# A change to a kernel

A Trainium2 kernel in raw Bass. Each change is traced through the code before it is run; then its result is given, and at the end why.

## The inputs

From the reference program:

~~~python
kernel_name = 'mk_seq_preln_d2_jaxref_r8_59c7b7'
~~~

The reference program's inputs, by name, type and shape:

~~~text
L0_attn_hidden_states: float32 [16, 512, 128]
L0_attn_Wq: float32 [128, 128]
L0_attn_Wk: float32 [128, 128]
L0_attn_Wv: float32 [128, 128]
L0_attn_Wo: float32 [128, 128]
L0_attn_norm_w: float32 [16]
L0_ffn_gate_w: float32 [16, 128]
L0_ffn_gate_bias: float32 [16]
L0_ffn_Wg: float32 [16, 64, 128]
L0_ffn_Wu: float32 [16, 64, 128]
L0_ffn_Wd: float32 [16, 128, 64]
L0_ffn_Ws_g: float32 [128, 128]
L0_ffn_Ws_u: float32 [128, 128]
L0_ffn_Ws_d: float32 [128, 128]
L1_attn_W_in: float32 [128, 4096]
L1_attn_W_ba: float32 [128, 32]
L1_attn_conv_w: float32 [3072, 1, 4]
L1_attn_dt_bias: float32 [16]
L1_attn_A_log: float32 [16]
L1_attn_norm_w: float32 [64]
L1_attn_W_o: float32 [1024, 128]
L1_ffn_in_proj_w: float32 [384, 128]
L1_ffn_in_proj_b: float32 [384]
L1_ffn_out_proj_w: float32 [128, 128]
L1_ffn_out_proj_b: float32 [128]
L1_ffn_ln1_g: float32 [128]
L1_ffn_ln1_b: float32 [128]
L1_ffn_ln2_g: float32 [128]
L1_ffn_ln2_b: float32 [128]
L1_ffn_wg: float32 [128, 8]
L1_ffn_w1: float32 [8, 128, 512]
L1_ffn_b1: float32 [8, 512]
L1_ffn_w2: float32 [8, 512, 128]
L1_ffn_b2: float32 [8, 128]
~~~

## The kernel

This version passes the check below. Parts that the changes do not touch are left out, as marked.

~~~python
from contextlib import ExitStack
import concourse.bass as bass
from concourse import mybir
F32 = mybir.dt.float32
ALU = mybir.AluOpType
ACT = mybir.ActivationFunctionType
AX_X = mybir.AxisListType.X
P = 128
D = 128
NSEQ, SEQ = 16, 512
NT = NSEQ * SEQ // P
LN_EPS = 1e-5
def semaphores(nc, ctx, phase):
    made = {}
    def sem(name):
        if name not in made:
            made[name] = nc.alloc_semaphore(name=f"{phase}_{name}")
        return made[name]
# ... lines 19 to 30 left out
def load_seq(x, s):
    return x[bass.ds(s * SEQ, SEQ), :].rearrange("(c p) d -> p c d", p=P)
# ... lines 33 to 37 left out
def linear_attention_phase(nc, x_in, x_out, wq_t, wk_t, wv_t, wo_t, norm_w):
# ... lines 39 to 43 left out
    with ExitStack() as ctx:
        def sb(name, shape):
            return ctx.enter_context(nc.sbuf_tensor("a_" + name, shape, F32))
        sem = semaphores(nc, ctx, "a")
# ... lines 48 to 66 left out
        on = sb("on", [P, NC * H, HD])
# ... lines 68 to 223 left out
        def _(dve):
# ... lines 225 to 251 left out
            def chunks(s, link, ahead=None):
                for c in range(NC):
                    half = (c % 2) * 2 * P
                    if ahead is not None and c == 1:
                        norm_sums(ahead, link)
                    if ahead is not None and c == 2:
# ... lines 258 to 299 left out
            first, _ = chain(dve, sem("first"), 0)
            norm_sums(0, first)
# ... lines 302 to 316 left out
def expert_phase(nc, x_in, x_out, gate_t, gate_bias, wg_t, wu_t, wd_t, wsg_t, wsu_t, wsd_t):
# ... lines 318 to 323 left out
    with ExitStack() as ctx:
        def sb(name, shape):
            return ctx.enter_context(nc.sbuf_tensor("b_" + name, shape, F32))
        sem = semaphores(nc, ctx, "b")
# ... lines 328 to 489 left out
        def _(dve):
# ... lines 491 to 550 left out
            def channels(s, link, ahead=None):
                for b in range(NB + 1):
                    if ahead is not None and b == 2:
                        norm_sums(ahead, link)
                    if ahead is not None and b == 4:
# ... lines 556 to 576 left out
            first, _ = chain(dve, sem("first"), 0)
            norm_sums(0, first)
            norm(0)
            route(0, first)
# ... lines 581 to 592 left out
CH = 64
NCH = SEQ // CH
NPAIR = NSEQ // 2
NSTEP = NPAIR * NCH
LEAD = 2
DH, DHD, DJ = 16, 64, 8
TAPS = 4
CHT = CH + TAPS - 1
GATES = 4 * DH
def pair_rows(x, p, b, q, n):
    return x[bass.ds(p * (2 * SEQ) + (b * SEQ + q * n * CH), n * CH), :].rearrange("(c t) d -> t c d", t=CH)
def gate_phase(nc, x_in, h_t, gates, decays, w_ba, dt_bias, a_log):
# ... lines 605 to 608 left out
    with ExitStack() as ctx:
        def sb(name, shape):
            return ctx.enter_context(nc.sbuf_tensor("g_" + name, shape, F32))
        sem = semaphores(nc, ctx, "g")
# ... lines 613 to 615 left out
        after = sb("after", [P, 2, CH])
# ... lines 617 to 642 left out
        def units(engine, iteration, first):
            for v in range(first, 2):
                iteration(0, v)
            with engine.Fori(1, NPAIR - 2) as p:
                for q in range(2):
                    iteration(p, q)
            for p in (NPAIR - 2, NPAIR - 1):
                for q in range(2):
                    iteration(p, q)
# ... lines 652 to 657 left out
        def _(sp):
            def hold(s, value):
                if not isinstance(value, int) or value > 0:
                    sp.wait_ge(s, value)
                    sp.sem_inc(sem("passed_sp"))
# ... lines 663 to 667 left out
            def iteration(p, q):
                v = 2 * p + q
                if have(p, q + 3):
                    hold(sem("h_ready"), v + 2)
                    for b in range(2):
                        sp.dma_start(xt[64 * b:64 * b + 64, (q + 3) % 2, :, :],
                                     pair_rows(x_in, p + (q + 3) // 2, b, (q + 3) % 2, NC))\
                          .then_inc(sem(f"x_loaded{(q + 3) % 2}"), 16)
                if have(p, q + 1):
                    hold(sem("hT_ready"), v + 2)
                    half = (q + 1) % 2
                    first = TAPS - 1 + half * NC * CH
                    for b in range(2):
                        sp.dma_start(h_t[:, bass.ds(2 * (p + (q + 1) // 2) + b, 1), first:first + NC * CH]
                                     .rearrange("d o (c t) -> d (o c) t", t=CH), hT[:, half, :, b, :])\
                          .then_inc(sem(f"hT_stored{half}"), 16)
                if have(p, q):
                    hold(sem("gates_ready"), v + 1)
                    sp.dma_start(gates[bass.ds(p * NCH + q * NC, NC), :, :].rearrange("c p f -> p c f"),
                                 out[:, q % 2, :, :, :].rearrange("p c a h -> p c (a h)"))\
                      .then_inc(sem(f"gates_stored{q % 2}"), 16)
                    hold(sem("masked"), NC * v + NC)
                    sp.dma_start(decays[bass.ds(p * NCH + q * NC, NC), :, :].rearrange("c p f -> p c f"),
                                 dec[:, q % 2, :, :, :].rearrange("p c h t -> p c (h t)"))\
                      .then_inc(sem(f"dec_stored{q % 2}"), 16)
            units(sp, iteration, -3)
# ... lines 694 to 699 left out
        def _(pool):
# ... lines 701 to 717 left out
            def iteration(p, q):
                v = 2 * p + q
                if have(p, q + 2):
                    pool.wait_ge(sem("var_ready"), v + 3)
                    pool.tensor_tensor(rstd[:, :], ve[:, :], mhalf[:, :], ALU.pow).then_inc(sem("rstd_ready"), 1)
            units(pool, iteration, -2)
        @block.scalar
        def _(act):
            act.wait_ge(sem("alog_ready"), 1)
            act.activation(neg_a[:, :], alog[:, :], ACT.Exp).then_inc(sem("a_ready"), 1)
            def iteration(p, q):
                v = 2 * p + q
                now, then = have(p, q), have(p, q + 1)
                def decay(c):
                    act.wait_ge(sem("exponents"), NC * v + c + 1)
                    act.activation(dec[:, q % 2, c, :, :].rearrange("p h t -> p (h t)"),
                                   pe_[:, c % 2, :, :].rearrange("p m e -> p (m e)"), ACT.Exp).then_inc(sem("decays"), 1)
                if now:
                    wait(act, sem(f"dec_stored{q % 2}"), 16 * p)
                    decay(0)
                if then:
                    half = (q + 1) % 2
                    act.wait_ge(sem("h_turned"), v + 2)
                    wait(act, sem(f"hT_stored{half}"), 32 * (p + (q + 1) // 2))
                    act.activation(hT[:, half, :, :, :].rearrange("p c b t -> p (c b t)"), ps[0][:, :], ACT.Copy)\
                       .then_inc(sem("hT_ready"), 1)
                if now:
                    decay(1)
                    act.wait_ge(sem("sums_ready"), v + 1)
                    wait(act, sem(f"gates_stored{q % 2}"), 16 * p)
                    act.activation(out[:, q % 2, :, 1, :], ps[2][:, 0:NC * DH].rearrange("p (c h) -> p c h", c=NC), ACT.Exp)
                    act.activation(out[:, q % 2, :, 2, :],
                                   ps[2][:, NC * DH:2 * NC * DH].rearrange("p (c h) -> p c h", c=NC), ACT.Exp)
                    for b in range(2):
                        last = act.activation(out[:, q % 2, :, 3, b * DJ:(b + 1) * DJ],
                                              ps[3][:, b * NC * DJ:(b + 1) * NC * DJ].rearrange("p (c j) -> p c j", c=NC),
                                              ACT.Exp)
                    last.then_inc(sem("gates_ready"), 1)
                if then:
                    act.wait_ge(sem("ba_ready"), v + 2)
                    act.activation(eb[:, :, :], ps[1][:, 0:NC * 2 * DH].rearrange("p (c e) -> p c e", c=NC)[:, :, 0:DH],
                                   ACT.Exp, scale=-1.0).then_inc(sem("eb_ready"), 1)
                if now:
                    decay(2)
                if then:
                    act.wait_ge(sem("aa_ready"), v + 2)
                    act.activation(ea[:, :, :], aa[:, :, :], ACT.Exp, scale=-1.0).then_inc(sem("ea_ready"), 1)
                    act.wait_ge(sem("ea_ready"), v + 2)
                    act.activation(la[:, :, :], ea[:, :, :], ACT.Ln, bias=1.0).then_inc(sem("la_ready"), 1)
                if now:
                    decay(3)
            units(act, iteration, -1)
        @block.tensor
        def _(pe):
# ... lines 772 to 774 left out
            def iteration(p, q):
                v = 2 * p + q
                now, then = have(p, q), have(p, q + 1)
                def exponents(c):
                    pe.wait_ge(sem("gu_ready"), NC * v + c + 1)
                    wait(pe, sem("decays"), NC * v + c - 1)
                    for m in range(2):
                        last = pe.matmul(pe_[:, c % 2, m, :], after[:, :, :].rearrange("p b s -> p (b s)"),
                                         gu[:, c % 2, m * DH // 2:(m + 1) * DH // 2, :].rearrange("p h t -> p (h t)"),
                                         start=True, stop=True)
                    last.then_inc(sem("exponents"), 1)
                if now:
                    exponents(0)
                if then:
                    pe.wait_ge(sem("h_ready"), v + 2)
                    wait(pe, sem("hT_ready"), v + 1)
                    for c in range(NC):
                        last = pe.transpose(ps[0][:, c * P:(c + 1) * P], h[:, c, :], ident[:, :])
                    last.then_inc(sem("h_turned"), 1)
                if now:
                    exponents(1)
                    wait(pe, sem("gates_ready"), v)
                    flat = gg[:, :, :].rearrange("p c h -> p (c h)")
                    pe.matmul(ps[2][:, 0:NC * DH], upto[:, :, :].rearrange("p b t -> p (b t)"), flat, start=True, stop=True)
                    pe.matmul(ps[2][:, NC * DH:2 * NC * DH], after[:, :, :].rearrange("p b t -> p (b t)"), flat,
                              start=True, stop=True)
                    for g in range(2):
                        for b in range(2):
                            last = pe.matmul(ps[3][64 * g:64 * g + 64, b * NC * DJ:(b + 1) * NC * DJ],
                                             of_seq[:, :, :].rearrange("p b t -> p t b")[:, :, b],
                                             gg[:, :, :].rearrange("p c (j g) -> p c j g", g=2)[:, :, :, g],
                                             start=True, stop=True)
                    last.then_inc(sem("sums_ready"), 1)
                if then:
                    pe.wait_ge(sem("hT_ready"), v + 2)
                    wait(pe, sem("aa_ready"), v + 1)
                    for c in range(NC):
                        last = pe.matmul(ps[1][:, c * 2 * DH:(c + 1) * 2 * DH],
                                         hT[:, (q + 1) % 2, c, :, :].rearrange("p b t -> p (b t)"),
                                         wba[:, :], start=True, stop=True)
                    last.then_inc(sem("ba_ready"), 1)
                if now:
                    exponents(2)
                    exponents(3)
            units(pe, iteration, -1)
        @block.vector
        def _(dve):
# ... lines 822 to 827 left out
            made = {"first": 0, "dve": 0, "last": 0}
            def iteration(p, q):
                v = 2 * p + q
                now, then, far = have(p, q), have(p, q + 1), have(p, q + 2)
                part = "dve" if not isinstance(p, int) else "first" if v < 2 else "last"
# ... lines 833 to 895 left out
            units(dve, iteration, -2)
            assert made["dve"] == DVE_LINKS, made
SB = 16
NBLK = P // SB
def delta_phase(nc, x_in, x_out, h_t, gates, decays, a_blocks, t_blocks, w_in, conv_t, norm_w, w_o):
    KV = DH * DHD
    HH = DH // 2
    HB = CH // 2
# ... lines 904 to 908 left out
    CONV_LEAD = 5
# ... lines 910 to 913 left out
    LAST = NSTEP - 1
    DVE_LINKS = 109
    with ExitStack() as ctx:
        def sb(name, shape):
            return ctx.enter_context(nc.sbuf_tensor("d_" + name, shape, F32))
        sem = semaphores(nc, ctx, "d")
# ... lines 920 to 947 left out
        cc = sb("cc", [P, DH])
        wr = sb("wr", [P, DH])
        dd = sb("dd", [P, 2, DH, CH])
        at = sb("at", [P, 2, DH, CH])
        qk = sb("qk", [P, 2, DH, CH])
        ablk = sb("ablk", [P, SB, SB])
        tblk = sb("tblk", [P, 2, SB, SB])
        one = sb("one", [P, SB, SB])
        prod = sb("prod", [P, SB, SB])
        ti = sb("ti", [P, DH, HB + SB])
        tt = sb("tt", [P, DH, CH])
        w4 = sb("w4", [P, DH, HB])
        w5 = sb("w5", [P, DH, HB])
        state = sb("state", [P, 2, DJ, DHD])
        r = sb("r", [P, KV])
        y = sb("y", [P, KV])
        o = sb("o", [P, KV])
        yT = sb("yT", [P, DJ, P])
        ms = sb("ms", [P, DH])
        f = sb("f", [P, DH])
        pa = ctx.enter_context(nc.psum_tensor("d_pa", [P, 4, 512], F32))
        pb = ctx.enter_context(nc.psum_tensor("d_pb", [P, 2, 512], F32))
        pc = ctx.enter_context(nc.psum_tensor("d_pc", [P, 2, 512], F32))
        A, B = 0, 2
        cwb = r
        def rows_of(b, u=None):
            return slice(64 * b, 64 * b + 64) if u is None else slice(64 * b + HB * u, 64 * b + HB * u + HB)
        def pair_of(g):
            return slice(64 * g, 64 * g + 64)
        def heads(t):
            return t.rearrange("p (h d) -> p h d", d=DHD)
        def half(m):
            return slice(HH * m, HH * m + HH)
        def cols(m):
            return slice(512 * m, 512 * m + 512)
        def spread(t, n=DHD):
            return t.unsqueeze(2).to_broadcast([t.shape[0], t.shape[1], n])
        def by_head(t):
            return t.rearrange("p g (j d) -> p j g d", d=DHD)
        def by_group(t):
            return t.rearrange("p (j g d) -> p j g d", g=2, d=DHD)
        def flat_state(t):
            return t[:, :, :, :].rearrange("p b j d -> p (b j) d")
        def two(t, slot):
            return t[:, slot:slot + 2, :].rearrange("p a c -> p (a c)")
        def tokens_of(u):
            return (u // QS) % 2, u % QS
        def keys(u, rows, j, b):
            n, here = tokens_of(u)
            return kq[rows, n, j, 0, here, b, :]
        def queries(u, rows, j, b):
            n, here = tokens_of(u)
            return kq[rows, n, j, 1, here, b, :]
        def raw(e):
            return pc if e == 1 else pa[:, A:A + 2, :]
        def conv_block(u, e):
            n = CB * ((u + 1) % QS) + e
            kind, j = n // DJ, n % DJ
            return kind, j, DJ * (1 - kind) + j, ((u + 1) // QS + 1) % 2
        def steps(engine, iteration):
            for u in range(-CONV_LEAD, 1):
                iteration(0, u)
            with engine.Fori(0, NPAIR - 1) as p:
                for u in range(1, NCH + 1):
                    iteration(p, u)
            for u in range(1, NCH + 1):
                iteration(NPAIR - 1, u)
        def have(p, u):
            s = NCH * p + u if isinstance(p, int) else u
            return s >= 0 and (not isinstance(p, int) or s <= LAST)
        def have_conv(p, u):
            return not isinstance(p, int) or (NCH * p + u + 1) // QS + 1 < NQ
        def wait(engine, s, value):
            if not isinstance(value, int) or value > 0:
                engine.wait_ge(s, value)
        def turns(p, u):
            return CB * (NCH * p + u + CONV_LEAD)
        def ready_kq(p, u, kinds=2):
            return 2 * DJ * ((NCH // QS) * p + u // QS) + DJ * kinds
        def carries(p, u):
            return (NCH - 1) * (p + u // NCH) + u % NCH
        def keeps(p, u):
            return (NCH - 1) * (p + u // NCH) + min(u % NCH + 1, NCH - 1)
        def carried(u):
            return u % NCH != 0
        def kept(u):
            return u % NCH != NCH - 1
        block = ctx.enter_context(nc.Block())
        WEIGHTS = 16 * 5
        X_AHEAD = 1
        @block.sync
        def _(sp):
            def hold(s, value):
                if not isinstance(value, int) or value > 0:
                    sp.wait_ge(s, value)
                    sp.sem_inc(sem("passed_sp"))
            def load_quad(n, pair):
                sp.dma_start(hq[:, n, :, :], h_t[:, bass.ds(2 * pair, 2), n * QT:n * QT + QH])\
                  .then_inc(sem(f"h_loaded{n}"), 16)
            def load_gates(slot, s):
                sp.dma_start(gt[:, slot, :, :].rearrange("p a h -> p (a h)"),
                             gates[bass.ds(s, 1), :, :].rearrange("o p f -> p (o f)"))\
                  .then_inc(sem(f"gates_loaded{slot}"), 16)
            def load_decays(slot, s):
                sp.dma_start(dd[:, slot, :, :].rearrange("p h t -> p (h t)"),
                             decays[bass.ds(s, 1), :, :].rearrange("o p f -> p (o f)"))\
                  .then_inc(sem(f"dd_loaded{slot}"), 16)
            for t in range(TAPS):
                sp.dma_start(crow[t * 2 * DJ:(t + 1) * 2 * DJ, :], conv_t[t, 0:2 * KV].rearrange("(b p) -> b p", p=P))\
                  .then_inc(sem("coefficients"), 16)
            load_quad(0, 0)
            sp.dma_start(wqk[:, :], w_in[:, 0:2 * KV]).then_inc(sem("wqk"), 16)
            load_quad(1, 0)
            for s in range(4):
                load_gates(s, s)
            for s in range(2):
                load_decays(s, s)
            sp.dma_start(wv[:, TAPS - 1, :], w_in[:, 2 * KV:3 * KV]).then_inc(sem("weights"), 16)
            sp.dma_start(wz[:, :], w_in[:, 3 * KV:4 * KV]).then_inc(sem("weights"), 16)
            sp.dma_start(wo[:, :, :], w_o.rearrange("(j m) d -> m j d", m=P)).then_inc(sem("weights"), 16)
            for g in range(2):
                sp.dma_start(nw[64 * g:64 * g + 64, :], norm_w.rearrange("(m o) -> m o", o=1)).then_inc(sem("weights"), 16)
            for t in range(TAPS):
                if t:
                    sp.wait_ge(sem("tap_scaled"), t)
                sp.dma_start(cwb[:, :], conv_t[t, 2 * KV:3 * KV].partition_broadcast(P)).then_inc(sem("filter"), 16)
            sp.wait_ge(sem("constants"), 1)
            sp.sem_inc(sem("stored"), 32)
            def iteration(p, u):
                i = NCH * p + u
                if have(p, u + 1):
                    hold(sem("at_ready"), 2 * (i + 1) + 2)
                    for n in range(NBLK):
                        c0 = SB * (n % (CH // SB))
                        sp.dma_start(a_blocks[n, :, :, :].rearrange("h s t -> s h t"),
                                     at[SB * n:SB * n + SB, (u + 1) % 2, :, c0:c0 + SB]).then_inc(sem("a_stored"), 16)
                    hold(sem("a_stored"), 16 * NBLK * (i + 2))
                    sp.dma_start(ablk[:, :, :], a_blocks.rearrange("n h s t -> (n h) s t")).then_inc(sem("a_loaded"), 16)
                if have(p, u) and have(p, u + 2):
                    hold(sem("qk_read"), 2 * i + 2)
                    load_decays(u % 2, i + 2)
                if have(p, u + 2):
                    if have(p, u):
                        hold(sem("z_sum"), i + 1)
                    pair, c = p + (u + 2) // NCH, (u + 2) % NCH
                    for t in range(TAPS):
                        for b in SEQS:
                            sp.dma_start(hs[:, u % 2, t, CH * b:CH * b + CH],
                                         h_t[:, bass.ds(2 * pair + b, 1), c * CH + t:c * CH + t + CH]
                                         .rearrange("d o t -> d (o t)")).then_inc(sem(f"hs_loaded{u % 2}"), 16)
                if have(p, u) and have(p, u + 3) and (not isinstance(p, int) or i >= 1):
                    hold(sem("o_ready"), i)
                    load_gates((u + 3) % 4, i + 3)
                if have(p, u - 1):
                    hold(sem("x_used"), i - 1 + X_AHEAD)
                    pair, c = p + (u - 1) // NCH, (u - 1) % NCH
                    for b in SEQS:
                        sp.dma_start(xt[rows_of(b), :], x_in[bass.ds(pair * (2 * SEQ) + c * CH + b * SEQ, CH), :])\
                          .then_inc(sem("x_loaded"), 16)
                if u % QS == 2 and have(p, u) and (not isinstance(p, int) or (i + 6) // QS < NQ):
                    hold(sem("conv_sum"), turns(p, u))
                    load_quad(((u + 6) // QS) % 2, p + (u + 6) // NCH)
                if have(p, u + 1):
                    hold(sem("inverse"), i + 2)
                    sp.dma_start(t_blocks[0].rearrange("n h r c -> (n h) r c"), tblk[:, 0, :, :]).then_inc(sem("ti_stored"), 16)
                    hold(sem("turned_back"), i + 2)
                    sp.dma_start(t_blocks[1].rearrange("n h r c -> (n h) r c"), tblk[:, 1, :, :]).then_inc(sem("tt_stored"), 16)
                    hold(sem("ti_stored"), 16 * (i + 2))
                    hold(sem("w5_sum"), i + 1)
                    for n in range(NBLK):
                        rows = slice(SB * n, SB * n + SB)
                        m = n % (CH // SB)
                        if m != 3:
                            c1 = SB if m == 1 else HB
                            sp.dma_start(ti[rows, :, c1:c1 + SB], t_blocks[0, n, :, :, :].rearrange("h r c -> r h c"))\
                              .then_inc(sem("ti_loaded"), 16)
                    hold(sem("tt_stored"), 16 * (i + 2))
                    hold(sem("solved"), 2 * (i + 1))
                    for n in range(NBLK):
                        rows, c0 = slice(SB * n, SB * n + SB), SB * (n % (CH // SB))
                        sp.dma_start(tt[rows, :, c0:c0 + SB], t_blocks[1, n, :, :, :].rearrange("h r c -> r h c"))\
                          .then_inc(sem("tt_loaded"), 16)
                if have(p, u - 1):
                    hold(sem("x_used"), i + X_AHEAD)
                    pair, c = p + (u - 1) // NCH, (u - 1) % NCH
                    for b in SEQS:
                        sp.dma_start(x_out[bass.ds(pair * (2 * SEQ) + c * CH + b * SEQ, CH), :], xo[rows_of(b), :])\
                          .then_inc(sem("stored"), 16)
            steps(sp, iteration)
            sp.wait_ge(sem("stored"), 32 * NSTEP + 32)
        @block.gpsimd
        def _(pool):
            def hold(s, value):
                if not isinstance(value, int) or value > 0:
                    pool.wait_ge(s, value)
                    pool.sem_inc(sem("passed_pool"))
            make_identity(pool, ident, sem("ident"))
            link, _ = chain(pool, sem("setup"), 0)
            link(pool.memset(mhalf[:, :], -0.5))
            link(pool.memset(half_power[:, :], 0.5))
            link(pool.memset(hk[:, :], 1.0))
            for t in (tt, ti, w4, w5):
                link(pool.memset(t[:, :, :], 0.0))
            for b in SEQS:
                own = rows_of(b)
                link(pool.affine_select(out=hk[own, :], in_=hk[own, :], compare_op=ALU.is_ge, fill=0.0, base=-SB,
                                        pattern=[[-HB, 2]], channel_multiplier=1))
                link(pool.affine_select(out=hk[own, :], in_=hk[own, :], compare_op=ALU.is_ge, fill=0.0, base=HB - 1,
                                        pattern=[[HB, 2]], channel_multiplier=-1))
            link(pool.memset(one[:, :, :], 0.0))
            link(pool.affine_select(out=one[:, :, :], in_=one[:, :, :], compare_op=ALU.not_equal, fill=1.0,
                                    base=0, pattern=[[-1, SB], [1, SB]], channel_multiplier=0))
            link(pool.tensor_tensor(hi[:, :], hk[:, 0:1], hk[:, 1:2], ALU.add))
            link(pool.memset(of_head[:, :], 0.0))
            for g in range(2):
                link(pool.memset(of_head[pair_of(g), g:g + 1], 1.0))
            pool.sem_inc(sem("constants"))
            def iteration(p, u):
                i = NCH * p + u
                if isinstance(p, int) and i < 1:
                    link, _ = chain(pool, sem("first_pool"), (2 * SB - 3) * (i + 1))
                else:
                    link, _ = chain(pool, sem("pool"), (2 * SB - 3) * (i - 1))
                if have(p, u + 1):
                    k = i + 1
                    pool.wait_ge(sem("n4_ready"), k + 1)
                    pool.tensor_tensor(nr[:, :], n4[:, :], half_power[:, :], ALU.pow).then_inc(sem("nr_ready"), 1)
                if have(p, u - 1):
                    pool.wait_ge(sem("ms_ready"), i)
                    pool.tensor_tensor(f[:, :], ms[:, :], mhalf[:, :], ALU.pow).then_inc(sem("f_ready"), 1)
                if have(p, u + 1):
                    k = i + 1
                    if have(p, u):
                        hold(sem("tt_loaded"), 16 * NBLK * k)
                    pool.tensor_copy(tblk[:, 0, :, :], one[:, :, :]).then_inc(sem("t_started"), 1)
                    hold(sem("t_started"), k + 1)
                    pool.wait_ge(sem("a_loaded"), 16 * k + 16)
                    for s in range(SB - 1):
                        n = SB - 1 - s
                        link(pool.tensor_tensor(prod[:, 0:n, 0:s + 1],
                                                ablk[:, s, s + 1:SB].unsqueeze(2).to_broadcast([P, n, s + 1]),
                                                tblk[:, 0, s, 0:s + 1].unsqueeze(1).to_broadcast([P, n, s + 1]), ALU.mult))
                        if s < SB - 2:
                            link(pool.tensor_tensor(tblk[:, 0, s + 1:SB, 0:s + 1], tblk[:, 0, s + 1:SB, 0:s + 1],
                                                    prod[:, 0:n, 0:s + 1], ALU.subtract))
                        else:
                            pool.tensor_tensor(tblk[:, 0, s + 1:SB, 0:s + 1], tblk[:, 0, s + 1:SB, 0:s + 1],
                                               prod[:, 0:n, 0:s + 1], ALU.subtract).then_inc(sem("inverse"), 1)
                    hold(sem("inverse"), k + 1)
                    pool.tensor_copy(tblk[:, 1, :, :], tblk[:, 0, :, :].rearrange("p c s -> p s c"))\
                        .then_inc(sem("turned_back"), 1)
            steps(pool, iteration)
        @block.scalar
        def _(act):
            def take_conv(p, u, e):
                done = turns(p, u) + e
                kind, j, col, n = conv_block(u, e)
                act.wait_ge(sem("conv_sum"), done + 1)
                wait(act, sem("kq_ready"), done - 1)
                act.activation(acc[:, e % 2, :].rearrange("p (b t) -> p b t", b=2), raw(e)[:, :, TAPS - 1:QH], ACT.Identity,
                               scale=cq[:, TAPS - 1, col:col + 1]).then_inc(sem("x_last"), 1)
            def square(u, kind):
                n, here = tokens_of(u)
                act.activation(sqT[:, kind, :, :].rearrange("p j (b t) -> p j b t", b=2), kq[:, n, :, kind, here, :, :],
                               ACT.Square).then_inc(sem("k_squared" if kind == 0 else "q_squared"), 1)
            def silu_conv(p, u, e):
                done = turns(p, u) + e
                kind, j, col, n = conv_block(u, e)
                act.wait_ge(sem("conv_done"), done + 1)
                act.activation(kq[:, n, j, kind, :, :, :].rearrange("p c b t -> p b c t"),
                               acc[:, e % 2, :].rearrange("p (b c t) -> p b c t", b=2, t=CH), ACT.Silu)\
                   .then_inc(sem("kq_ready"), 1)
            def silu(to, of):
                return act.activation(to, of, ACT.Silu)
            act.wait_ge(sem("coef_turned"), 1)
            act.activation(cq[:, :, :].rearrange("p t b -> p (t b)"), pb[:, 0, 0:TAPS * 2 * DJ], ACT.Copy)\
               .then_inc(sem("coef_ready"), 1)
            act.wait_ge(sem("coef_ready"), 1)
            act.sem_inc(sem("passed_act"))
            def iteration(p, u):
                i = NCH * p + u
                k, n = i + 1, i + 2
                conv = have_conv(p, u)
                now, past, then, far = have(p, u), have(p, u - 1), have(p, u + 1), have(p, u + 2)
                if conv:
                    take_conv(p, u, 0)
                if then:
                    act.wait_ge(sem("v_sum"), 2 * k + 1)
                    if now:
                        act.wait_ge(sem("r_ready"), i + 1)
# ... lines 1238 to 1243 left out
                if now:
                    act.wait_ge(sem("t4_sum"), i + 1)
                    for b, w in BLOCKS:
                        low = slice(64 * b + HB * w, 64 * b + HB * w + SB)
                        last = act.activation(tt[low, :, HB * w + SB:HB * w + HB],
                                              pb[low, 1, DH * SB:2 * DH * SB].rearrange("p (h c) -> p h c", c=SB),
# ... lines 1250 to 1270 left out
                if now:
                    act.wait_ge(sem("t5_sum"), i + 1)
                    for b in SEQS:
                        last = act.activation(tt[rows_of(b, 0), :, HB:CH],
# ... lines 1275 to 1301 left out
            steps(act, iteration)
        @block.tensor
        def _(pe):
            def hold(s, value):
                if not isinstance(value, int) or value > 0:
                    pe.wait_ge(s, value)
                    pe.sem_inc(sem("passed"))
# ... lines 1309 to 1367 left out
            def iteration(p, u):
# ... lines 1369 to 1387 left out
                if now:
# ... lines 1389 to 1391 left out
                    for h in range(DH):
                        for b, w in BLOCKS:
                            rows = rows_of(b, w)
                            last = pe.matmul(pb[rows, 0, h * SB:(h + 1) * SB], at[rows, u % 2, h, HB * w:HB * w + HB],
                                             ti[rows, h, HB:HB + SB], start=True, stop=True)
# ... lines 1397 to 1407 left out
                if now:
                    hold(sem("w4_ready"), i + 1)
                    hold(sem("tt_loaded"), 16 * NBLK * (i + 1))
# ... lines 1411 to 1413 left out
                    for h in range(DH):
                        for b in SEQS:
                            rows = rows_of(b, 0)
                            last = pe.matmul(pb[rows, 0, (DH + h) * SB:(DH + h + 1) * SB], tt[rows, h, 0:HB], w4[rows, h, 0:SB],
                                             start=True, stop=True)
                        for b, w in BLOCKS:
                            rows = rows_of(b, w)
                            last = pe.matmul(pb[rows, 1, (DH + h) * SB:(DH + h + 1) * SB], w4[rows, h, :],
                                             tt[rows, h, HB * w + SB:HB * w + HB], start=True, stop=True)
# ... lines 1423 to 1427 left out
                if now:
                    hold(sem("t4_ready"), i + 1)
                    for h in range(DH):
                        for b in SEQS:
                            last = pe.matmul(pb[rows_of(b, 1), 0, h * HB:(h + 1) * HB], at[rows_of(b, 0), u % 2, h, HB:CH],
                                             ti[rows_of(b, 0), h, 0:HB], start=True, stop=True)
# ... lines 1434 to 1436 left out
                if now:
                    hold(sem("w5_ready"), i + 1)
                    hold(sem("tt4_ready"), i + 1)
                    for h in range(DH):
                        for b in SEQS:
                            last = pe.matmul(pb[rows_of(b, 0), 1, h * HB:(h + 1) * HB], w5[rows_of(b, 1), h, :],
                                             tt[rows_of(b, 1), h, HB:CH], start=True, stop=True)
# ... lines 1444 to 1456 left out
                if now:
# ... lines 1458 to 1461 left out
                    for m in HALVES:
                        for h in range(HH * m, HH * m + HH):
                            for b in SEQS:
                                last = pe.matmul(pc[rows_of(b), m, (h % HH) * DHD:(h % HH + 1) * DHD],
                                                 tt[rows_of(b), h, :], r[rows_of(b), h * DHD:(h + 1) * DHD],
                                                 start=True, stop=True)
                        last.then_inc(sem("solved"), 1)
                if far and kept(u + 2):
                    if then:
                        hold(sem("z_taken"), k + 1)
                    hold(sem("kq_ready"), ready_kq(p, u + 2, 1))
                    turn_keys(u + 2).then_inc(sem("k_turned"), 1)
                if past:
                    hold(sem("on_ready"), i)
                    if cv:
                        hold(sem("conv_done"), turns(p, u) + CB)
                    elif then:
                        hold(sem("qk_read"), 2 * k + 1)
                    for j in range(DJ):
                        last = pe.transpose(pa[:, A + j // 4, (j % 4) * P:(j % 4 + 1) * P], o[:, j * P:(j + 1) * P],
                                            ident[:, :])
                    last.then_inc(sem("o_turned"), 1)
                if now and kept(u):
                    hold(sem("y_ready"), 2 * i + 2)
                    hold(sem("kw_ready"), keeps(p, u))
                    for h in range(DH):
                        j, g = h // 2, h % 2
                        own = slice(h * DHD, (h + 1) * DHD)
                        for b in SEQS:
                            last = pe.matmul(pc[pair_of(g), b, j * DHD:(j + 1) * DHD],
                                             ktok[rows_of(b), u % 2, own], y[rows_of(b), own], start=True, stop=True)
                    last.then_inc(sem("update"), 1)
                if now and carried(u):
                    hold(sem("yT_ready"), i)
                    against_state(u, queries, pa[:, A:A + 2, :]).then_inc(sem("qs"), 1)
                if past:
                    hold(sem("yT_ready"), i)
                    for j in range(DJ):
                        last = pe.matmul(pb[:, 0, 0:D], yT[:, j, :], wo[:, j, :], start=(j == 0), stop=(j == DJ - 1))
                    last.then_inc(sem("out_ready"), 1)
                if far:
                    hold(sem("n4_ready"), n + 1)
                    hold(sem("q_squared"), n + 1)
                    sum_squares(1).then_inc(sem("q_summed"), 1)
                if now:
                    if far and kept(u + 2):
                        hold(sem("kw_ready"), keeps(p, u + 2))
                    elif then:
                        hold(sem("z_taken"), k + 1)
                    else:
                        hold(sem("o_ready"), i)
                    hold(sem("y_ready"), 2 * i + 2)
                    for m in HALVES:
                        for h in range(HH * m, HH * m + HH):
                            for b in SEQS:
                                last = pe.matmul(pa[rows_of(b), B + m, (h % HH) * DHD:(h % HH + 1) * DHD],
                                                 qk[rows_of(b), u % 2, h, :], y[rows_of(b), h * DHD:(h + 1) * DHD],
                                                 start=True, stop=True)
                        last.then_inc(sem("o_sum"), 1)
            steps(pe, iteration)
        @block.vector
        def _(dve):
            dve.wait_ge(sem("weights"), WEIGHTS)
            for t in range(TAPS):
                dve.wait_ge(sem("filter"), 16 * t + 16)
                dve.tensor_tensor(wv[:, t, :], wv[:, TAPS - 1, :], cwb[:, :], ALU.mult).then_inc(sem("tap_scaled"), 1)
            dve.tensor_scalar(wo[:, :, :], wo[:, :, :], nw[:, 0:1], None, ALU.mult).then_inc(sem("wo_scaled"), 1)
            dve.wait_ge(sem("tap_scaled"), TAPS)
            dve.wait_ge(sem("wo_scaled"), 1)
            dve.wait_ge(sem("constants"), 1)
            dve.wait_ge(sem("coef_ready"), 1)
            dve.sem_inc(sem("weights_ready"))
            dve.sem_inc(sem("x_used"), X_AHEAD)
            def filter_block(p, u, e, link):
                kind, j, col, n = conv_block(u, e)
                dve.wait_ge(sem("x_last"), turns(p, u) + e + 1)
                own = acc[:, e % 2, :].rearrange("p (b t) -> p b t", b=2)
                for t in range(TAPS - 1):
                    last = dve.scalar_tensor_tensor(out=own, in0=raw(e)[:, :, t:t + QT], scalar=cq[:, t, col:col + 1],
                                                    in1=own, op0=ALU.mult, op1=ALU.add)
                    if t < TAPS - 2:
                        link(last)
                last.then_inc(sem("conv_done"), 1)
            def weigh(p, u, m):
                s = NCH * p + u
                dve.wait_ge(sem("kkq"), 2 * s + m + 1)
                dve.wait_ge(sem("dd_ready"), 2 * s + m + 1)
                by_g = lambda t: t.rearrange("p (j g) t -> p g j t", g=2)
                here = B if m else A
                sums = pa[:, here:here + 2, :].rearrange("p g (j a t) -> p g j a t", a=2, t=CH)
                decay = by_g(dd[:, u % 2, half(m), :])
                dve.tensor_tensor(by_g(at[:, u % 2, half(m), :]), decay, sums[:, :, :, 0, :], ALU.mult)\
                   .then_inc(sem("at_ready"), 1)
                dve.tensor_tensor(by_g(qk[:, u % 2, half(m), :]), decay, sums[:, :, :, 1, :], ALU.mult)\
                   .then_inc(sem("qk_read"), 1)
            made = {"first": 0, "dve": 0, "last": 0}
            def iteration(p, u):
                i = NCH * p + u
                k, n = i + 1, i + 2
                now, past, then, far = have(p, u), have(p, u - 1), have(p, u + 1), have(p, u + 2)
                cv = have_conv(p, u)
                part = "dve" if not isinstance(p, int) else "first" if i < 1 else "last"
                link, links = chain(dve, sem(part), made[part] + (DVE_LINKS * p if part == "dve" else 0))
                if then:
                    weigh(p, u + 1, 0)
                    weigh(p, u + 1, 1)
                if now and carried(u):
                    dve.wait_ge(sem("ks"), carries(p, u))
                    dve.tensor_tensor(by_group(r[:, :]), by_head(pc[:, :, :]),
                                      gt[:, u % 4, 1, :].rearrange("p (j g) -> p j g", g=2).unsqueeze(3)
                                      .to_broadcast([P, DJ, 2, DHD]), ALU.mult).then_inc(sem("ks_taken"), 1)
                if now:
                    dve.wait_ge(sem("w4_sum"), i + 1)
                    dve.tensor_scalar(w4[:, :, 0:SB], pb[:, 0, 0:DH * SB].rearrange("p (h c) -> p h c", c=SB), hi[:, 0:1],
# ... lines 1576 to 1593 left out
                if now:
                    dve.wait_ge(sem("t4_sum"), i + 1)
                    for b in SEQS:
                        own = rows_of(b, 0)
                        last = dve.tensor_tensor(ti[own, :, 0:SB], ti[own, :, HB:HB + SB],
                                                 pb[own, 0, DH * SB:2 * DH * SB].rearrange("p (h c) -> p h c", c=SB),
# ... lines 1600 to 1670 left out
            steps(dve, iteration)
            assert made["dve"] == DVE_LINKS, made
AH, AHD = 4, 32
# ... lines 1674 to 1676 left out
def attention_rows(x, u, c):
    return x.rearrange("(l n) d -> l n d", l=NSEQ)[:, bass.ds(u * (4 * AN) + c * AN, AN), :]
def attention_phase(nc, x_in, y_out, route, in_t, in_b, in_b_cols, out_t, out_b, ln_g, ln_b, wg):
# ... lines 1680 to 1683 left out
    with ExitStack() as ctx:
        def sb(name, shape):
            return ctx.enter_context(nc.sbuf_tensor("e_" + name, shape, F32))
        sem = semaphores(nc, ctx, "e")
# ... lines 1688 to 1712 left out
        on = sb("on", [P, NC, D])
# ... lines 1714 to 1726 left out
        first = sb("first", [P, NC])
# ... lines 1728 to 1827 left out
        def _(pe):
# ... lines 1829 to 1847 left out
            def scores(u):
                pe.wait_ge(sem("qkT_ready"), u + 1)
                for j in range(AH):
                    rows = slice(AHD * j, AHD * j + AHD)
                    for c in range(NC):
                        here = slice(c * P, (c + 1) * P)
                        last = pe.matmul(ps[4 + j][:, here], qT[rows, here], kT[rows, here], start=True, stop=True)
# ... lines 1855 to 1903 left out
        def _(dve):
# ... lines 1905 to 1959 left out
            def choose(u, link):
# ... lines 1961 to 1968 left out
                link(dve.tensor_reduce(first[:, :], hit[:, :, :], AX_X, ALU.max))
                link(dve.tensor_tensor(rt[:, :, 0, :], hit[:, :, :], spread(first), ALU.is_equal))
# ... lines 1971 to 2000 left out
def linear_expert_phase(nc, x_in, y_in, route, x_out, w1_rows, b1_t, w2_rows, b2, ln_g, ln_b):
# ... lines 2002 to 2004 left out
    with ExitStack() as ctx:
        def sb(name, shape):
            return ctx.enter_context(nc.sbuf_tensor("f_" + name, shape, F32))
        sem = semaphores(nc, ctx, "f")
        ident = sb("ident", [P, P])
        before = sb("before", [P, P])
# ... lines 2011 to 2130 left out
        def _(dve):
# ... lines 2132 to 2152 left out
            with dve.Fori(0, NSEQ // 2) as v:
                for odd in range(2):
# ... lines 2155 to 2159 left out
                    dve.tensor_copy(cur[:, :, :], cw[:, bass.ds(u * NC, NC), :]).then_inc(sem("cur_ready"), 1)
# ... lines 2161 to 2192 left out
def build(nc, a, out):
# ... lines 2194 to 2198 left out
    gates = scratch("gates", (NSTEP, P, GATES))
    decays = scratch("decays", (NSTEP, P, DH * CH))
    a_blocks = scratch("a_blocks", (NBLK, DH, SB, SB))
    t_blocks = scratch("t_blocks", (2, NBLK, DH, SB, SB))
# ... lines 2203 to 2207 left out
    delta_phase(nc, x2, x3, h_t, gates, decays, a_blocks, t_blocks, a["w_in"], a["conv_t"], a["l1_norm_w"], a["w_o"])
# ... lines 2209 to 2243 left out
~~~

## The check

Each version is built for the chip and then run in the instruction-level simulator with its race detector on. The run must end, and the outputs must be finite and agree with the reference within bounds. A version can fail by a data race, a semaphore race, a deadlock, NaN or inf, wrong values, a read of memory that it has not written, or a refusal by the build. The simulator fills memory that was never written with NaN and refuses most reads of bytes that still belong to an earlier tile. The race detector takes semaphore waits and drains, with what follows from them, as order. Queue order serves between TensorE's matmuls and transposes, except in the row-tile case below; on another engine it does not order a compute instruction's write after an earlier compute instruction's read, whatever the distance. It also counts as data races, when nothing orders them, two engines on one PSUM bank and 32-partition quadrant, reads included; two matmuls from different row tiles of one tiling mode into one bank and quadrant; and two Pool instructions in which different Q7 cores both read or both write the same 16 partitions, the cores being counted from each operand's start partition. A wait on an engine's compute instruction covers its earlier compute instructions. Most reads of SBUF or PSUM bytes last written under another tensor's name are refused, padding included.

## Change 1, to the kernel above

~~~diff
--- before.py
+++ after.py
@@ -998,6 +998,9 @@
         def queries(u, rows, j, b):
             n, here = tokens_of(u)
             return kq[rows, n, j, 1, here, b, :]
+        def by_token(t, pitch, n, first):
+            return bass.AP(t[:, :, :].tensor if t is ablk else t[:, :, :, :].tensor, SB * n * DH // SB * pitch + first,
+                           [[SB, SB], [pitch, DH], [1, SB]])
         def raw(e):
             return pc if e == 1 else pa[:, A:A + 2, :]
         def conv_block(u, e):
@@ -1077,12 +1080,11 @@
                 i = NCH * p + u
                 if have(p, u + 1):
                     hold(sem("at_ready"), 2 * (i + 1) + 2)
+                    hold(sem("inverse"), i + 1)
                     for n in range(NBLK):
                         c0 = SB * (n % (CH // SB))
-                        sp.dma_start(a_blocks[n, :, :, :].rearrange("h s t -> s h t"),
-                                     at[SB * n:SB * n + SB, (u + 1) % 2, :, c0:c0 + SB]).then_inc(sem("a_stored"), 16)
-                    hold(sem("a_stored"), 16 * NBLK * (i + 2))
-                    sp.dma_start(ablk[:, :, :], a_blocks.rearrange("n h s t -> (n h) s t")).then_inc(sem("a_loaded"), 16)
+                        sp.dma_start(by_token(ablk, SB * SB, n, 0), at[SB * n:SB * n + SB, (u + 1) % 2, :, c0:c0 + SB])\
+                          .then_inc(sem("a_loaded"), 16)
                 if have(p, u) and have(p, u + 2):
                     hold(sem("qk_read"), 2 * i + 2)
                     load_decays(u % 2, i + 2)
@@ -1109,23 +1111,19 @@
                     load_quad(((u + 6) // QS) % 2, p + (u + 6) // NCH)
                 if have(p, u + 1):
                     hold(sem("inverse"), i + 2)
-                    sp.dma_start(t_blocks[0].rearrange("n h r c -> (n h) r c"), tblk[:, 0, :, :]).then_inc(sem("ti_stored"), 16)
-                    hold(sem("turned_back"), i + 2)
-                    sp.dma_start(t_blocks[1].rearrange("n h r c -> (n h) r c"), tblk[:, 1, :, :]).then_inc(sem("tt_stored"), 16)
-                    hold(sem("ti_stored"), 16 * (i + 2))
                     hold(sem("w5_sum"), i + 1)
                     for n in range(NBLK):
                         rows = slice(SB * n, SB * n + SB)
                         m = n % (CH // SB)
                         if m != 3:
                             c1 = SB if m == 1 else HB
-                            sp.dma_start(ti[rows, :, c1:c1 + SB], t_blocks[0, n, :, :, :].rearrange("h r c -> r h c"))\
+                            sp.dma_start(ti[rows, :, c1:c1 + SB], by_token(tblk, 2 * SB * SB, n, 0))\
                               .then_inc(sem("ti_loaded"), 16)
-                    hold(sem("tt_stored"), 16 * (i + 2))
+                    hold(sem("turned_back"), i + 2)
                     hold(sem("solved"), 2 * (i + 1))
                     for n in range(NBLK):
                         rows, c0 = slice(SB * n, SB * n + SB), SB * (n % (CH // SB))
-                        sp.dma_start(tt[rows, :, c0:c0 + SB], t_blocks[1, n, :, :, :].rearrange("h r c -> r h c"))\
+                        sp.dma_start(tt[rows, :, c0:c0 + SB], by_token(tblk, 2 * SB * SB, n, SB * SB))\
                           .then_inc(sem("tt_loaded"), 16)
                 if have(p, u - 1):
                     hold(sem("x_used"), i + X_AHEAD)
@@ -1181,7 +1179,7 @@
                         hold(sem("tt_loaded"), 16 * NBLK * k)
                     pool.tensor_copy(tblk[:, 0, :, :], one[:, :, :]).then_inc(sem("t_started"), 1)
                     hold(sem("t_started"), k + 1)
-                    pool.wait_ge(sem("a_loaded"), 16 * k + 16)
+                    pool.wait_ge(sem("a_loaded"), 16 * NBLK * (k + 1))
                     for s in range(SB - 1):
                         n = SB - 1 - s
                         link(pool.tensor_tensor(prod[:, 0:n, 0:s + 1],
~~~

### Trace

1. The diff, in its order:
 - `by_token` is new: a hand-built `bass.AP` over `ablk` or `tblk`.
 - In SP's A transfer, the DRAM bounce through `a_blocks` goes. Eight DMAs run from `at` straight into `ablk` on `a_loaded`, after a new `hold(sem("inverse"), i + 1)`. `a_stored` goes.
 - In SP's T transfer, the `t_blocks` stores and the semaphores `ti_stored` and `tt_stored` go. `ti` and `tt` are filled straight from `tblk` slots 0 and 1, and the `turned_back` hold moves down.
 - On Pool, the `a_loaded` target becomes `16 * NBLK * (k + 1)`.

2. Sizes. `P` = 128 and `SB` = 16, so `NBLK` = 8. `ablk` is `[P, 16, 16]`, a row of 256 elements. `tblk` is `[P, 2, 16, 16]`, a row of 512. With `DH` = 16 the offset `SB * n * DH // SB * pitch + first` equals 16·n·pitch + first. The pitch is 256 for `ablk` and 512 for `tblk`, exactly one row of each. Block n is meant to start at partition 16n.

3. Does the flat arithmetic stay inside the tensor? For `ablk`, n = 7 the start is 28672. The largest reach is 15·16 + 15·256 + 15 = 4095, so the last element is 32767 of 32768. For `tblk`, n = 7, first = 256: 57344 + 256 + 240 + 7680 + 15 = 65535 of 65536. Read flat, both are in bounds.

4. Do the shapes agree? `at[SB*n:SB*n+SB, slot, :, c0:c0+SB]` is (s 16, h 16, t 16). `by_token` is (16, 16, 16) with steps 16, pitch and 1: row s inside a partition, head h as partition 16n + h, then t. As flat indexing this reproduces the old `(n h) s t` layout. For `tblk` it gives (r, h, c), matching `ti[rows, :, c1:c1+SB]`. The intended mapping is right.

5. Is the operand a legal SBUF access? The pattern is `[[SB, SB], [pitch, DH], [1, SB]]`. Dim 0 steps 16 elements, a sixteenth of `ablk`'s row, so dim 0 does not walk partitions. The partition walk sits in dim 1, with a step of one whole row. The Trainium skill's DMA page says that the DGE takes the partition from dim 0 only and applies later steps inside that partition's row. It adds that neuron-cc rejects the plain transposed form of such a pattern. This operand is that form: free-dimension index first, partition index second. The earlier code kept partitions leading on every SBUF side and put the permutation on DRAM (`"h s t -> s h t"`), where any dimension order is plain addressing. The exemption for a destination walked through a DGE shape register does not obviously apply: all shapes here are constants.

6. What happens if the build lets it through? By the DGE rule, dim 1's step of 256 elements runs on in one partition: 15·256 elements past the start, out of `ablk`'s 1 KiB row into whatever follows. The same holds for reads from `tblk`. Only a model that indexes flatly gives the intended bytes. So the operand is refused, or mis-addresses, or works under flat treatment alone.

7. Counts for A. At k = 0 (i = -1), eight DMAs give `a_loaded` = 128, and Pool waits for 16·8·1 = 128. At k = 1 it is 256 against 256. At the last step, k = 127, it is 16384 against 16·8·128 = 16384. These agree.

8. Can a DMA overwrite `ablk` while Pool reads it? For step i+1, SP holds `inverse` at i + 1, which Pool's last subtract of step i increments. Pool's final product reading `ablk` is before it on the linked chain. This closes. It also keeps two steps' `a_loaded` increments apart, since `inverse` for step i needs the full count of step i. The `at` read is later covered by `inverse` at i + 2, since Pool gets there only after `a_loaded`.

9. Does anything hold Pool off `tblk` slot 0 while the `ti` DMAs read it? Before, `ti_stored` was held by SP before the `tt` loads, so Pool's `hold(sem("tt_loaded"), 16 * NBLK * k)` covered the slot 0 read. Now slot 0 is read by the six DMAs that increment `ti_loaded`, and slot 1 by those that increment `tt_loaded`.

10. First trips. SP at i = -1 holds `inverse` 1, issues six `ti` DMAs, holds `turned_back` 1, then issues eight `tt` DMAs; the `w5_sum` and `solved` targets are 0 and skipped. Pool at i = 0 (k = 1) waits for `n4_ready` 2 and `tt_loaded` 128, then runs `tensor_copy(tblk[:, 0, :, :], one[:, :, :])`. The `past` branch is off, so no `ms_ready` wait. None of the printed waits names `ti_loaded`. `n4_ready` 2 belongs to n = 1, handled at i = -1, before the `now` work that consumes `ti`.

11. Could the queue order those DMAs? The skill says completion is not FIFO per issuing engine and that a later DMA's full count says nothing about an earlier one. So on the printed waits the `ti` reads of step 0 and Pool's overwrite are unordered: a second fault, a data race. In a middle trip, `ms_ready` at i may carry the order through DVE's `w4_sum` wait, but the `ms` lines are left out. The first trip does not have that cover.

12. Slot 1: Pool's next write to `tblk[:, 1]` follows `tt_loaded` of the previous step, which closes it. `tt` writes still follow `solved` 2(i+1), and `ti` writes follow `w5_sum` i+1. `turned_back` at i + 2 stands before the slot 1 reads, so data is present. No cycle appears: the new hold before step i+1's A load needs only step i's inverse.

13. Weighing. Two faults stand. The operand of step 5 does not lead with partitions and would be met at build. The missing order of step 10 would be met only in a run, as a race between the `ti` DMAs and Pool's copy. The build stage comes first, so the forecast is a refusal of the hand-built SBUF pattern. A data race is next in line should the builder and simulator index the pattern flatly.

Verdict before the run: the build refuses it (chance of passing: 12 in 100).

### Result

The version was refused by the build.

~~~text
ValueError: I-3024: neuron-cc cannot compile the DMA traced at kernel.py:1086. Its destination access pattern on d_ablk is [[16, 16], [256, 16], [1, 16]] ([step, count] in elements, after Bass reshaped it to match the other side), starting at element 0. Dim 0 has a step of 16, but dim 0 on SB visits partitions, which are 256 elements apart in this tensor. To stay inside one partition, make that partition dim 0 with a count of 1 and put the steps in later dims, for example tile[p : p + 1, :].rearrange("o (a b) -> o a b", b=...). To visit several partitions, step a multiple of 256 elements, or issue one DMA for each step of dim 0.
  line 2240, in kernel: r = run_bass_kernel_spmd(nc, [arrays], core_ids=[0])
~~~

## Trying a fix

Step 5 found this fault. The refused pattern [[16, 16], [256, 16], [1, 16]] is `by_token` on `ablk` for block 0: its dim 0 steps 16 where a partition spans 256. The two `tblk` calls share that step. Step 10's missing order is also mended.

~~~diff
--- before.py
+++ after.py
@@ -999,7 +999,4 @@
             n, here = tokens_of(u)
             return kq[rows, n, j, 1, here, b, :]
-        def by_token(t, pitch, n, first):
-            return bass.AP(t[:, :, :].tensor if t is ablk else t[:, :, :, :].tensor, SB * n * DH // SB * pitch + first,
-                           [[SB, SB], [pitch, DH], [1, SB]])
         def raw(e):
             return pc if e == 1 else pa[:, A:A + 2, :]
@@ -1084,6 +1081,7 @@
                     for n in range(NBLK):
                         c0 = SB * (n % (CH // SB))
-                        sp.dma_start(by_token(ablk, SB * SB, n, 0), at[SB * n:SB * n + SB, (u + 1) % 2, :, c0:c0 + SB])\
-                          .then_inc(sem("a_loaded"), 16)
+                        for h in range(DH):
+                            sp.dma_start(ablk[DH * n + h:DH * n + h + 1, :, :],
+                                         at[SB * n:SB * n + SB, (u + 1) % 2, h, c0:c0 + SB]).then_inc(sem("a_loaded"), 16)
                 if have(p, u) and have(p, u + 2):
                     hold(sem("qk_read"), 2 * i + 2)
@@ -1118,12 +1116,18 @@
                         if m != 3:
                             c1 = SB if m == 1 else HB
-                            sp.dma_start(ti[rows, :, c1:c1 + SB], by_token(tblk, 2 * SB * SB, n, 0))\
-                              .then_inc(sem("ti_loaded"), 16)
+                            for h in range(DH):
+                                sp.dma_start(ti[rows, h, c1:c1 + SB], tblk[DH * n + h:DH * n + h + 1, 0, :, :])\
+                                  .then_inc(sem("ti_rows"), 16)
+                    hold(sem("ti_rows"), 16 * 6 * DH * (i + 2))
+                    sp.sem_inc(sem("ti_loaded"), 16 * 6)
                     hold(sem("turned_back"), i + 2)
                     hold(sem("solved"), 2 * (i + 1))
                     for n in range(NBLK):
                         rows, c0 = slice(SB * n, SB * n + SB), SB * (n % (CH // SB))
-                        sp.dma_start(tt[rows, :, c0:c0 + SB], by_token(tblk, 2 * SB * SB, n, SB * SB))\
-                          .then_inc(sem("tt_loaded"), 16)
+                        for h in range(DH):
+                            sp.dma_start(tt[rows, h, c0:c0 + SB], tblk[DH * n + h:DH * n + h + 1, 1, :, :])\
+                              .then_inc(sem("tt_rows"), 16)
+                    hold(sem("tt_rows"), 16 * NBLK * DH * (i + 2))
+                    sp.sem_inc(sem("tt_loaded"), 16 * NBLK)
                 if have(p, u - 1):
                     hold(sem("x_used"), i + X_AHEAD)
@@ -1180,5 +1184,5 @@
                     pool.tensor_copy(tblk[:, 0, :, :], one[:, :, :]).then_inc(sem("t_started"), 1)
                     hold(sem("t_started"), k + 1)
-                    pool.wait_ge(sem("a_loaded"), 16 * NBLK * (k + 1))
+                    pool.wait_ge(sem("a_loaded"), 16 * NBLK * DH * (k + 1))
                     for s in range(SB - 1):
                         n = SB - 1 - s
~~~

Each DMA now moves one head: one partition of `ablk` or `tblk` against 16 token partitions, so partitions lead on both sides. SP relays `ti_loaded` and `tt_loaded` in their old totals of 96 and 128, after the row counts, which also closes the slot 0 race. Risks: shapes (1, 16, 16) and (16, 16) rest on the builder's reshaping, `a_loaded` climbs to 262144, and 352 DMAs per step are many. Slightly better than even. Chance of passing: 52 in 100.

The patched version passed the check.

The run confirms that the builder takes shapes (1, 16, 16) and (16, 16) together and that the patched version passes; it was not run on a chip. The patch cures the fault and keeps the change's direct transfers. "`a_loaded` climbs to 262144" is false: `NSTEP` is 64, so 131072. SP now waits for `ti_rows` and `tt_rows` before it issues its later DMAs. The lines that wait on `ti_loaded` are left out, so only the run speaks for its total of 96 a step. The slot 0 order was not tested alone, so no run shows that there was a race to close.

## Why change 1 failed

The rule comes from the message: dim 0 of an SBUF pattern visits partitions. The Trainium skill's DMA page agrees, and the flat bounds of step 3 do not help. Before the change the permutation stood on DRAM, and partitions led on the SBUF sides.

Slot 0 needs its readers finished before Pool overwrites it. The `ti_stored` hold before the `tt` loads gave that order by a wait; the change removed that wait.

On a chip. The build refuses this version, so no program exists and nothing reaches a chip.

The trace in hindsight. The forecast was right. Step 5 decided it: dim 0 steps 16 elements while the partitions sit in dim 1.

Step 7 has a false number: "At the last step, k = 127, it is 16384". `NSTEP` is 8·8 = 64, so the last k is 63 and the count is 16·8·64 = 8192 on both sides; the agreement it claims still holds.

Step 6 left refusal or flat treatment open; the result settles it for `ablk`. The second fault that the trace claimed, Pool's copy over `tblk` slot 0 beside the `ti` reads, never showed in a run, since the build stopped first. The patched version does not have it: SP holds `ti_rows` before it raises `tt_loaded`, so Pool's `tt_loaded` wait covers the slot 0 read. Step 11 goes too far in saying that a later DMA's full count says nothing about an earlier one. Within one ring, that is one queue of one DMA engine, a later packet's write comes after an earlier packet's read, so the `tt` completions cover the `ti` reads on rings that both use. Nothing is ordered across engines, but by the DMA page's rule for k the outermost counts of 16 put the `ti` and the `tt` DMAs alike on all 16 engines, so step 11's race is likely not there. Step 11's middle trip rests on left-out `ms` lines.

To carry over. When the SBUF side of a DMA is a hand-built access pattern, compare dim 0's step with the tensor's row length: dim 0 steps whole rows or has a count of 1, and later dims stay inside the row. Flat bounds that fit do not make the pattern legal. When a DRAM bounce is removed, check too which waits its stores carried.
